# A change to a kernel

A Trainium2 kernel in raw Bass. Each change is traced through the code before it is run; then its result is given, and at the end why.

## The inputs

From the reference program:

~~~python
kernel_name = 'mk_decoder_preln_d1_seqx_r8_e332f2'
~~~

The reference program's inputs, by name, type and shape:

~~~text
x: float32 [64, 128, 128]
ctx_768: float32 [64, 77, 96]
L0_attn_attention_mask: int32 [8, 512]
L0_attn_Wq: float32 [128, 128]
L0_attn_bq: float32 [128]
L0_attn_Wk: float32 [128, 128]
L0_attn_bk: float32 [128]
L0_attn_Wv: float32 [128, 128]
L0_attn_bv: float32 [128]
L0_attn_Wd: float32 [128, 128]
L0_attn_bd: float32 [128]
L0_attn_gamma: float32 [128]
L0_attn_beta: float32 [128]
L0_xattn_Wq: float32 [128, 128]
L0_xattn_bq: float32 [128]
L0_xattn_Wk: float32 [96, 128]
L0_xattn_bk: float32 [128]
L0_xattn_Wv: float32 [96, 128]
L0_xattn_bv: float32 [128]
L0_xattn_Wo: float32 [128, 128]
L0_xattn_bo: float32 [128]
L0_ffn_router_w: float32 [8, 128]
L0_ffn_w1: float32 [8, 128, 512]
L0_ffn_w2: float32 [8, 512, 128]
~~~

## The kernel

This version passes the check below. Parts that the changes do not touch are left out, as marked.

~~~python
from contextlib import ExitStack
import concourse.bass as bass
from concourse import mybir
F32 = mybir.dt.float32
I32 = mybir.dt.int32
U32 = mybir.dt.uint32
ALU = mybir.AluOpType
ACT = mybir.ActivationFunctionType
AX = mybir.AxisListType
ds = bass.ds
P = 128
NB = 64
T = 4
NG = NB // T
NH, HD = 16, 8
HG = 4
NK, CK = 77, 96
E, F = 8, 512
FC = F // P
CAP = max(1, int(1.25 * NB * P / E * 2))
B = 2
BLK = B * P
REG = CAP + BLK
NREG = 2 * E
EMPTY = NREG * REG
NBLK = NB // B + E
ROW = P + 3
BIG = float(1 << 20)
CLAMP = 10000.0
SCALE = HD ** -0.5
EPS = 1e-5
EPS_ATTN, EPS_ATTN_LN = 1e-6, 1e-12
V_BQ, V_BK, V_BV, V_BD, V_GAMMA, V_BETA, V_BQ2, V_BK2, V_BV2, V_BO2 = range(10)
NV = 10
W_Q, W_K, W_V, W_D, W_Q2, W_O2 = range(6)
USES = [("xnT", "L"), ("aoT", "R"), ("xn2T", "M"), ("q", "L"), ("x2", "R"), ("kp0", "L"), ("kp1", "L"),
# ... lines 37 to 39 left out
LAG = {"N": -1, "L": 0, "M": 1, "X": 2, "R": 3, "W": 4, "V": 5}
def runs(stage, i):
    return not isinstance(i, int) or 0 <= i - LAG[stage] < NG
def use_of(name, i):
    at = [n for n, _ in USES].index(name)
    bank = at % 2
    mine = [s for n, s in USES[bank::2]]
    if isinstance(i, int):
        before = sum(min(max(i - LAG[s], 0), NG) for s in mine)
    else:
        before = i * len(mine) - sum(LAG[s] for s in mine)
    return bank, before + sum(1 for n, s in USES[bank:at:2] if runs(s, i))
def decoder_layer(nc, x, ctxT, wA, wC, wr, w1, w2, vrow, vcol, out, expert_rows, y_rows):
    with ExitStack() as ctx:
        def sb(name, shape, dt=F32):
            return ctx.enter_context(nc.sbuf_tensor(name, shape, dt))
        def sem(name):
            return ctx.enter_context(nc.semaphore(name))
# ... lines 58 to 66 left out
        before = sb("before", [P, P])
# ... lines 68 to 74 left out
        tok_i = sb("tok_i", [P, NB], I32)
        e_i = sb("e_i", [P, 3, 2, E], I32)
        e_f = sb("e_f", [P, 3, 2, E])
        j_i = sb("j_i", [P, 1], I32)
        j_f = sb("j_f", [P, 1])
        zeros = sb("zeros", [P, 1024])
        tail = sb("tail", [P, B, ROW])
        xs = sb("xs", [P, NB, P])
        st = sb("st", [P, T, 6])
        mv = sb("mv", [P, T, 2])
        rs = sb("rs", [P, T])
        shift = sb("shift", [P, T])
        xn = sb("xn", [P, T, P])
        xb_xbeta = sb("xb_xbeta", [P, 2 * T, P])
        xb, xbeta = xb_xbeta[:, 0:T], xb_xbeta[:, T:2 * T]
        xnT = sb("xnT", [P, T * P])
        eq = sb("eq", [P, T * P])
        rq = sb("rq", [P, T * P])
        qT = sb("qT", [P, T * P])
        kvb = sb("kvb", [P, T, 2 * P + 1])
        ek = sb("ek", [P, T, P])
        rk = sb("rk", [P, T, P])
# ... lines 97 to 107 left out
        x1, hg = x1_hg[:, 0:T], x1_hg[:, T:2 * T]
# ... lines 109 to 127 left out
        mv3 = sb("mv3", [P, T, 2])
        rs3 = sb("rs3", [P, T])
        xn3 = sb("xn3", [P, T, P])
        row = sb("row", [P, T, ROW])
        xn3T = sb("xn3T", [P, T * P])
        lgT = sb("lgT", [E, T * P])
        lg = sb("lg", [P, T, E])
        top = sb("top", [P, 2, T])
        hot = sb("hot", [P, T, 2, E])
        hot_kept = sb("hot_kept", [P, T, 2, E])
        eg_kept = sb("eg_kept", [P, T])
        tie = sb("tie", [P, T, E])
        tiem = sb("tiem", [P, T])
        low = sb("low", [P, T, E])
        gap = sb("gap", [P, T])
        eg = sb("eg", [P, T])
        eg1 = sb("eg1", [P, T])
        carry = sb("carry", [P, T + 1, 2 * E])
        rank = sb("rank", [P, 2, T, 2 * E])
        pos = sb("pos", [P, T, 2 * E])
# ... lines 148 to 151 left out
        slot = sb("slot", [P, T * 2], U32)
# ... lines 153 to 175 left out
        bank = [ctx.enter_context(nc.psum_tensor(f"bank{m}", [P, 512], F32)) for m in range(2)]
        S = ctx.enter_context(nc.psum_tensor("S", [P, HG, 512], F32))
        PT = [ctx.enter_context(nc.psum_tensor(f"PT{m}", [P, 512], F32)) for m in range(2)]
# ... lines 179 to 187 left out
        xn_ready, xb_ready, xbeta_ready = sem("xn_ready"), sem("xb_ready"), sem("xbeta_ready")
# ... lines 189 to 192 left out
        hn_ready, hg_part, hg_ready, x1_ready, x1_kept = (sem("hn_ready"), sem("hg_part"), sem("hg_ready"),
                                                          sem("x1_ready"), sem("x1_kept"))
        stats2, moments2, rs2_part, rs2_ready = sem("stats2"), sem("moments2"), sem("rs2_part"), sem("rs2_ready")
        xn2_ready = sem("xn2_ready")
        kblk_ready, scored = sem("kblk_ready"), sem("scored")
        m_raw, m_clipped, z_ready, z_clipped, p_ready = (sem("m_raw"), sem("m_clipped"), sem("z_ready"),
                                                         sem("z_clipped"), sem("p_ready"))
        pt_filled, pt_freed, rd_ready = sem("pt_filled"), sem("pt_freed"), sem("rd_ready")
        stats3, moments3, rs3_part, rs3_ready = sem("stats3"), sem("moments3"), sem("rs3_part"), sem("rs3_ready")
        xn3_ready, chosen, placed, eg_ready, sent = (sem("xn3_ready"), sem("chosen"), sem("placed"),
                                                     sem("eg_ready"), sem("sent"))
        kept, routed = sem("kept"), sem("routed")
        ranked, ranks_read, row_filled = sem("ranked"), sem("ranks_read"), sem("row_filled")
        table_steps, tails_known, tails_in = sem("table_steps"), sem("tails_known"), sem("tails_in")
        tab_ready, tabT_filled, tables_ready = sem("tab_ready"), sem("tabT_filled"), sem("tables_ready")
        w1_ready, w2_ready = ([sem(f"{name}{m}") for m in range(4)] for name in ("w1_ready", "w2_ready"))
        xt_in, xt_used, meta_ready, xtT_ready, h_filled, hT_ready, yT_filled, yT_ready, y_filled, ys_ready, \
            y_sent = ([sem(f"{name}{m}") for m in range(4)] for name in (
                "xt_in", "xt_used", "meta_ready", "xtT_ready", "h_filled", "hT_ready", "yT_filled", "yT_ready",
                "y_filled", "ys_ready", "y_sent"))
        y_in, y_added, out_ready, out_stored = ([sem(f"{name}{m}") for m in range(2)] for name in (
            "y_in", "y_added", "out_ready", "out_stored"))
        CLEARS = 2 * NB * P // (P * 8) + 1
        block = ctx.enter_context(nc.Block())
        CHOOSE, PLACE = 13, 16
        def bc(ap, axis, n):
            ap = ap.unsqueeze(axis)
            shape = list(ap.shape)
            shape[axis] = n
            return ap.broadcast_to(shape)
        def group(t, g):
            return t[:, ds(g * T, T), :] if not isinstance(g, int) else t[:, g * T:(g + 1) * T, :]
        def tile_of(g):
            return lambda b: (xs[:, g * T + b, :] if isinstance(g, int)
                              else xs[:, ds(g * T + b, 1), :].rearrange("p a h -> p (a h)"))
        def wait_apart(eng, sem, count):
            if not isinstance(count, int):
                count = eng.to_reg(count)
            eng.wait_ge(consts, 5)
            eng.wait_ge(sem, count)
        def iterations(eng, body):
            for i in range(LAG["V"] + 1):
                body(i)
            with eng.Fori(LAG["V"] + 1, NG - 1) as i:
                body(i)
            for i in range(NG - 1, NG + LAG["V"]):
                body(i)
        def write_tails(sp):
            sp.wait_ge(tails_known, 1)
            sp.wait_ge(sent, NG * T * 2 * 16)
            for r in range(NREG):
                at = sp.value_load(tail_i[0:1, r:r + 1], min_val=0, max_val=EMPTY - BLK)
                sp.dma_start(expert_rows[ds(at, BLK), :].rearrange("(p a) r -> p a r", a=B), tail[:]).then_inc(tails_in, 16)
        def ffn(eng, body, last):
            for k in range(2):
                for step in range(8):
                    body(k, step // 4, step % 4)
                with eng.Fori(2, NBLK // 4) as r:
                    for u in range(4):
                        body(k, r, u)
                for u in range(last):
                    body(k, NBLK // 4, u)
        def block_at(k, r, u, lag):
            if isinstance(r, int) and not 0 <= 4 * r + u - lag < NBLK:
                return None
            return (u - lag) % 4, k * (NBLK // 4) + r + (u - lag) // 4, r * 4 + (u - lag)
        def block_before(slot, used, back):
            at, n = (slot - back) % 4, used + (slot - back) // 4
            return None if isinstance(n, int) and n < 0 else (at, n)
        def entry(row, j):
            return tab_i[row:row + 1, j:j + 1] if isinstance(j, int) else tab_i[row:row + 1, ds(j, 1)]
        def ffn_load(sp):
# ... lines 265 to 267 left out
            def body(k, r, u):
                t = block_at(k, r, u, 0)
                if t is None:
                    return
                slot, used, j = t
                if not (isinstance(used, int) and used == 0):
                    sp.wait_ge(xt_used[slot], used)
                    sp.wait_ge(meta_ready[slot], used)
                at = sp.value_load(entry(k, j), min_val=0, max_val=EMPTY)
                sp.dma_start(xt[:, slot], expert_rows[ds(at, BLK), :].rearrange("(p a) r -> p a r", a=B))\
                  .then_inc(xt_in[slot], 16)
# ... lines 279 to 284 left out
            def body(k, r, u):
                t = block_at(k, r, u, 0)
                if t is not None:
                    slot, used, _ = t
                    pe.wait_ge(xt_in[slot], (used + 1) * 16)
                    p = block_before(slot, used, 2)
                    if p is not None:
                        pe.wait_ge(xtT_ready[p[0]], p[1] + 1)
                    for a in range(B):
                        ins = pe.transpose(bank[slot % 2][:, a * P:(a + 1) * P], xt[:, slot, a, 0:P], ident[:])
                    ins.then_inc(xt_used[slot], 1)
                t = block_at(k, r, u, 1)
                if t is not None:
                    slot, used, _ = t
                    pe.wait_ge(w1_ready[slot], used + 1)
                    pe.wait_ge(xtT_ready[slot], used + 1)
                    p = block_before(slot, used, 2)
                    if p is not None:
                        pe.wait_ge(hT_ready[p[0]], p[1] + 1)
                    for c in range(FC):
                        ins = pe.matmul(S[:, 2 * (slot % 2) + c // 2, (c % 2) * BLK:(c % 2 + 1) * BLK],
                                        w1_e[:, slot % 2, c * P:(c + 1) * P], xtT[:, slot % 2, :], start=True, stop=True)
                    ins.then_inc(h_filled[slot], 1)
                t = block_at(k, r, u, 2)
                if t is not None:
                    slot, used, _ = t
                    pe.wait_ge(w2_ready[slot], used + 1)
                    pe.wait_ge(hT_ready[slot], used + 1)
                    p = block_before(slot, used, 2)
                    if p is not None:
                        pe.wait_ge(ys_ready[p[0]], p[1] + 1)
                    for c in range(FC):
                        ins = pe.matmul(PT[slot % 2][:, 0:BLK], w2_e[:, slot % 2, c * P:(c + 1) * P],
                                        hT[:, slot % 2, c * BLK:(c + 1) * BLK], start=(c == 0), stop=(c == FC - 1))
                    ins.then_inc(yT_filled[slot], 1)
                t = block_at(k, r, u, 3)
                if t is not None:
                    slot, used, _ = t
                    pe.wait_ge(yT_ready[slot], used + 1)
                    for a in range(B):
                        ins = pe.transpose(PT[slot % 2][:, BLK + a * P:BLK + (a + 1) * P],
                                           yT[:, slot % 2, a * P:(a + 1) * P], ident[:])
                    ins.then_inc(y_filled[slot], 1)
            ffn(pe, body, 3)
        def ffn_vector(dve):
            def body(k, r, u):
                t = block_at(k, r, u, 0)
                if t is not None:
                    slot, used, j = t
                    e = dve.value_load(entry(2 + k, j), min_val=0, max_val=E - 1)
                    p = block_before(slot, used, 2)
                    if p is not None:
                        wait_apart(dve, h_filled[p[0]], p[1] + 1)
                    dve.tensor_copy(w1_e[:, slot % 2, :], w1_s[:, ds(e * F, F)]).then_inc(w1_ready[slot], 1)
                    dve.wait_ge(xt_in[slot], (used + 1) * 16)
                    if not (isinstance(used, int) and used == 0):
                        dve.wait_ge(ys_ready[slot], used)
                    dve.tensor_copy(meta[:, slot], xt[:, slot, :, P:ROW]).then_inc(meta_ready[slot], 1)
                    dve.wait_ge(xt_used[slot], used + 1)
                    dve.tensor_copy(xtT[:, slot % 2, :], bank[slot % 2][:, 0:BLK]).then_inc(xtT_ready[slot], 1)
                t = block_at(k, r, u, 2)
                if t is not None:
                    slot, used, _ = t
                    dve.wait_ge(yT_filled[slot], used + 1)
                    dve.tensor_copy(yT[:, slot % 2, :], PT[slot % 2][:, 0:BLK]).then_inc(yT_ready[slot], 1)
                t = block_at(k, r, u, 3)
                if t is not None:
                    slot, used, _ = t
                    if not (isinstance(used, int) and used == 0):
                        dve.wait_ge(y_sent[slot], used * B * 16)
                    dve.tensor_copy(yt[:, slot, :], meta[:, slot, :, 0].bitcast(I32))
                    dve.wait_ge(y_filled[slot], used + 1)
                    for a in range(B):
                        ins = dve.tensor_scalar(ys[:, slot, a, :], PT[slot % 2][:, BLK + a * P:BLK + (a + 1) * P],
                                                meta[:, slot, a, 1 + k:2 + k], None, ALU.mult)
                    ins.then_inc(ys_ready[slot], 1)
# ... lines 361 to 363 left out
        def ffn_scalar(act):
            def body(k, r, u):
                t = block_at(k, r, u, 1)
                if t is not None:
                    slot, used, j = t
                    e = act.value_load(entry(2 + k, j), min_val=0, max_val=E - 1)
                    p = block_before(slot, used, 2)
                    if p is not None:
                        wait_apart(act, yT_filled[p[0]], p[1] + 1)
                    act.copy(w2_e[:, slot % 2, :], w2_s[:, ds(e * (FC * P), FC * P)]).then_inc(w2_ready[slot], 1)
                    act.wait_ge(h_filled[slot], used + 1)
                    q = 2 * (slot % 2)
                    act.activation(hT[:, slot % 2, :], S[:, q:q + 2, :].rearrange("p q c -> p (q c)"), ACT.Gelu)\
                       .then_inc(hT_ready[slot], 1)
# ... lines 378 to 380 left out
        def ffn_scatter(pool):
            def body(k, r, u):
                t = block_at(k, r, u, 3)
                if t is not None:
                    slot, used, _ = t
                    wait_apart(pool, ys_ready[slot], used + 1)
                    for a in range(B):
                        pool.indirect_dma_start(
                            out=y_rows[k], out_offset=bass.IndirectOffsetOnAxis(ap=yt[:, slot, a:a + 1], axis=0),
                            in_=ys[:, slot, a, :], in_offset=None,
                            bounds_check=NB * P - 1, oob_is_err=False).then_inc(y_sent[slot], 16)
            ffn(pool, body, 3)
        def make_tables(dve):
            done = [0]
            def step(ins):
                ins.then_inc(table_steps, 1)
                done[0] += 1
                dve.wait_ge(table_steps, done[0])
            step(dve.tensor_scalar(cnt[:], carry[:, 0, :], float(CAP), None, ALU.min))
            step(dve.tensor_tensor(tail_f[:], cnt[:], e_f[:, 0].rearrange("p k e -> p (k e)"), ALU.add))
            dve.tensor_scalar(tail_i[:], tail_f[:], 1.0, None, ALU.add).then_inc(tails_known, 1)
            step(dve.tensor_scalar(cnt_i[:], cnt[:], float(BLK - 1), None, ALU.add))
            step(dve.tensor_scalar(cnt_i[:], cnt_i[:], BLK.bit_length() - 1, None, ALU.arith_shift_right))
# ... lines 404 to 421 left out
        def load_y(sp):
            for slot in range(4):
                sp.wait_ge(y_sent[slot], 2 * (NBLK // 4) * B * 16)
            def body(r, u):
                if not (isinstance(r, int) and r == 0):
                    sp.wait_ge(y_added[u], r)
                g = r * 2 + u
                for k in range(2):
                    src = (y_rows[k][g * T * P:(g + 1) * T * P] if isinstance(g, int)
                           else y_rows[k][ds(g * (T * P), T * P)])
                    sp.dma_start(yb[:, u, k], src.rearrange("(b s) h -> s b h", s=P)).then_inc(y_in[u], 16)
            halves(sp, body)
        def halves(eng, body):
            for u in range(2):
                body(0, u)
            with eng.Fori(1, NG // 2) as r:
                for u in range(2):
                    body(r, u)
        def combine(dve):
            def body(r, u):
                dve.wait_ge(y_in[u], (r + 1) * 32)
                if not (isinstance(r, int) and r == 0):
                    dve.wait_ge(out_stored[u], r * 16)
                dve.tensor_tensor(ob[:, u], yb[:, u, 0], yb[:, u, 1], ALU.add).then_inc(y_added[u], 1)
                dve.wait_ge(y_added[u], r + 1)
                dve.tensor_tensor(ob[:, u], ob[:, u], group(xs, r * 2 + u), ALU.add).then_inc(out_ready[u], 1)
            halves(dve, body)
        def store_out(act):
            def body(r, u):
                g = r * 2 + u
                act.wait_ge(out_ready[u], r + 1)
                dst = out[g * T:(g + 1) * T] if isinstance(g, int) else out[ds(g * T, T)]
                act.dma_start(dst.rearrange("b s h -> s b h"), ob[:, u]).then_inc(out_stored[u], 16)
            halves(act, body)
            for u in range(2):
                act.wait_ge(out_stored[u], NG // 2 * 16)
        @block.tensor
        def _(pe):
# ... lines 460 to 463 left out
            def begin(name, i):
                m, u = use_of(name, i)
                if not (isinstance(u, int) and u == 0):
                    pe.wait_ge(freed[m], u)
                return bank[m], filled[m]
            def scores(g, b, quadrants=range(HG)):
                n = g * T + b
                pe.wait_ge(kblk_ready, n + 1)
                for q in quadrants:
                    if not (isinstance(n, int) and n == 0):
                        pe.wait_ge(z_ready, n * 4 - 3 + q)
                    ins = pe.matmul(S[:, q, 0:HG * NK], q2[32 * q:32 * q + 32, b * P:(b + 1) * P],
                                    kblk[32 * q:32 * q + 32, b].rearrange("p h k -> p (h k)"),
                                    start=True, stop=True)
                    if q % 2:
                        ins.then_inc(scored, 1)
            def transposes(g, b, c):
                n = g * T + b
                if not (isinstance(n, int) and n == 0 and c < 2):
                    pe.wait_ge(pt_freed, n * 4 + c - 1)
                for h in range(HG):
                    at = (c * HG + h) * NK
                    ins = pe.transpose(PT[c % 2][0:NK, h * P:(h + 1) * P], z[:, b % 2, at:at + NK], ident[:])
                ins.then_inc(pt_filled, 1)
            def weights_T(g, b):
                pe.wait_ge(p_ready, g * T + b + 1)
                transposes(g, b, 0)
                transposes(g, b, 1)
# ... lines 492 to 504 left out
            def output_T(g, b, i):
                m, u = use_of(f"pv{b}", i)
                pe.wait_ge(freed[m], u + 1)
                dst, done = begin(f"pvT{b}", i)
                for half in range(2):
                    ins = pe.transpose(dst[:, half * P:(half + 1) * P], pvs[:, b % 2, half * P:(half + 1) * P],
                                       ident[:])
                ins.then_inc(done, 1)
            def each_tile(name, i, lhsT, rhs, width=P, tiles=range(T)):
                dst, done = begin(name, i)
                for n, b in enumerate(tiles):
                    ins = pe.matmul(dst[:, n * width:(n + 1) * width], lhsT(b), rhs(b), start=True, stop=True)
                ins.then_inc(done, 1)
            def transpose_tiles(name, i, src):
                dst, done = begin(name, i)
                for b in range(T):
                    ins = pe.transpose(dst[:, b * P:(b + 1) * P], src(b), ident[:])
                ins.then_inc(done, 1)
            def part(ap):
                return lambda b: ap[:, b * P:(b + 1) * P]
            def body(i):
                L, M, X, R = (runs(stage, i) for stage in "LMXR")
# ... lines 527 to 534 left out
                if X:
                    if not (isinstance(gr, int) and gr < 1):
                        pe.wait_ge(ranks_read, gr)
                    scores(gx, 0, range(2, 4))
                if M:
                    pe.wait_ge(xn2_ready, gm * T + T)
                    transpose_tiles("xn2T", i, lambda b: xn2[:, b, :])
                if L:
# ... lines 543 to 588 left out
                if R:
                    pe.wait_ge(xn3_ready, gr * T + T)
                    transpose_tiles("xn3T", i, lambda b: xn3[:, b, :])
                if X:
                    by_values(gx, 2, i)
                if M:
                    pe.wait_ge(ctx_in, gm * 16 + 16)
                    dst, done = begin("k2T", i)
                    pe.matmul(dst[:, 0:T * NK], wC_s[:, 0], cg[:], start=True, stop=True).then_inc(done, 1)
# ... lines 598 to 606 left out
                if R:
                    m, u = use_of("lgT", i)
                    pe.wait_ge(z_ready, (gx * T + T) * 4 if X else NB * 4)
                    wait_apart(pe, freed[m], u + 1)
                    for b in range(T):
# ... lines 612 to 626 left out
                if R:
                    pe.wait_ge(chosen, (gr + 1) * CHOOSE)
                    if not (isinstance(gr, int) and gr == 0):
                        pe.wait_ge(ranks_read, gr)
                    flat = hot[:].rearrange("p b k e -> p (b k e)")
                    pe.matmul(ranks[:, 0:T * 2 * E], before[:], flat, start=True, stop=True)
# ... lines 633 to 635 left out
            def keys_and_values(i, half):
                each_tile(f"kp{half}", i, part(xnT), lambda b: wA_s[:, W_K:W_V + 1].rearrange("p a h -> p (a h)"),
                          width=2 * P, tiles=range(2 * half, 2 * half + 2))
            def numerators(i, half):
                m, u = use_of(f"kv{half}", i)
                pe.wait_ge(freed[m], u + 1)
                each_tile(f"nd{half}", i, part(qT), lambda b: kvm[:, b, :], width=P + NH,
                          tiles=range(2 * half, 2 * half + 2))
# ... lines 644 to 648 left out
        def _(sp):
            sp.dma_start(vb[:], vrow.unsqueeze(0).broadcast_to([P, NV, P])).then_inc(weights_in, 16)
            sp.dma_start(vc[:], vcol).then_inc(weights_in, 16)
            sp.dma_start(wA_s[:], wA).then_inc(weights_in, 16)
            sp.dma_start(wC_s[:], wC).then_inc(weights_in, 16)
            sp.dma_start(wr_s[:], wr).then_inc(weights_in, 16)
            def load_x(g):
                if not (isinstance(g, int) and g == 0):
                    sp.wait_ge(x_in, g * 16)
                src = x[ds(g * T, T)] if not isinstance(g, int) else x[g * T:(g + 1) * T]
                sp.dma_start(group(xs, g), src.rearrange("b s h -> s b h")).then_inc(x_in, 16)
            def load_ctx(g):
                c = T * NK
                if not (isinstance(g, int) and g == 0):
                    b, n = use_of("v2", g - 1 + LAG["M"])
                    sp.wait_ge(filled[b], n + 1)
                src = ctxT[:, ds(g * c, c)] if not isinstance(g, int) else ctxT[:, g * c:(g + 1) * c]
                sp.dma_start(cg[:], src).then_inc(ctx_in, 16)
            load_x(0)
            load_ctx(0)
            load_x(1)
            sp.dma_start(w1_s[:], w1).then_inc(ffn_in, 16)
            sp.dma_start(w2_s[:], w2).then_inc(ffn_in, 16)
            load_x(2)
            load_ctx(1)
            load_x(3)
            load_ctx(2)
            with sp.Fori(3, NG - 1) as g:
                load_x(g + 1)
                load_ctx(g)
            load_ctx(NG - 1)
            write_tails(sp)
            ffn_load(sp)
            load_y(sp)
        @block.scalar
        def _(act):
# ... lines 685 to 695 left out
            def empty(dst, name, i, cols=512, rows=P, **kw):
                b, n = use_of(name, i)
                act.wait_ge(filled[b], n + 1)
                if kw:
                    act.activation(dst, bank[b][0:rows, 0:cols], ACT.Identity, **kw).then_inc(freed[b], 1)
                else:
                    act.copy(dst, bank[b][0:rows, 0:cols]).then_inc(freed[b], 1)
            def normal(dst, src, rs, shift, rs_ready, ready, g):
                act.wait_ge(rs_ready, 2 * g + 2)
                for b in range(T):
                    act.activation(dst(b), src(b), ACT.Identity, bias=shift[:, b:b + 1], scale=rs[:, b:b + 1])\
                       .then_inc(ready, 1)
            def exponentials(g, b):
                n = g * T + b
                act.wait_ge(z_clipped, n + 1)
                act.activation(z[:, b % 2, :], z[:, b % 2, :], ACT.Exp).then_inc(p_ready, 1)
            def weights_T(g, b, quadrants):
                n = g * T + b
                for c in quadrants:
                    act.wait_ge(pt_filled, n * 4 + c + 1)
                    act.copy(pT[:, b % 2, c * 512:(c + 1) * 512], PT[c % 2][0:NK, :]).then_inc(pt_freed, 1)
            def products(b, i):
                empty(pvs[:, b % 2, :], f"pv{b}", i, cols=2 * P)
            def body(i):
                N, L, M, X, R, W = (runs(stage, i) for stage in "NLMXRW")
# ... lines 721 to 745 left out
                if W:
                    if not (isinstance(gw, int) and gw == 0):
                        act.wait_ge(sent, gw * (T * 2 * 16))
                    act.copy(row[:, :, 0:P], xn3[:]).then_inc(row_filled, 1)
                if X:
                    exponentials(gx, 1)
                    weights_T(gx, 1, range(2))
                if L:
                    empty(cT[:], "cT", i)
                if X:
                    weights_T(gx, 1, range(2, 4))
                    products(1, i)
                    exponentials(gx, 2)
                    weights_T(gx, 2, range(2))
                if R:
                    empty(xn3T[:], "xn3T", i)
                if X:
                    weights_T(gx, 2, range(2, 4))
                    products(2, i)
                if M:
                    empty(k2[:], "k2T", i, cols=T * NK, bias=vc[:, V_BK2:V_BK2 + 1])
                if X:
# ... lines 768 to 780 left out
                if R:
                    act.wait_ge(chosen, (gr + 1) * CHOOSE)
                    act.activation(eg[:], gap[:], ACT.Exp).then_inc(eg_ready, 1)
                if M:
                    m, u = use_of("v2", i)
# ... lines 786 to 791 left out
            act.wait_ge(x_in, 16)
            normal(lambda b: xn[:, b, :], tile_of(0), rs, shift, rs_ready, xn_ready, 0)
            iterations(act, body)
            ffn_scalar(act)
            store_out(act)
        @block.gpsimd
        def _(pool):
            pool.memset(ones[:], 1.0).then_inc(consts, 1)
            pool.memset(expo[:], -0.5)
            pool.memset(zeros[:], 0.0)
            pool.memset(tail[:], 0.0)
            pool.memset(carry[:], 0.0)
            pool.memset(ident[:], 0.0)
            pool.memset(before[:], 1.0)
            pool.memset(bmask[:], 1.0)
            pool.iota(tok_i[:], pattern=[[P, NB]], base=0, channel_multiplier=1)
            pool.iota(e_i[:, 0], pattern=[[E * REG, 2], [REG, E]], base=-1, channel_multiplier=0)
            pool.iota(e_i[:, 1], pattern=[[0, 2], [-1, E]], base=E, channel_multiplier=0)
            pool.iota(e_i[:, 2], pattern=[[0, 2], [1, E]], base=0, channel_multiplier=0)
# ... lines 811 to 829 left out
            pool.tensor_copy(j_f[:], j_i[:]).then_inc(consts, 1)
            def inverse_root(dst, mv, eps, moments, part, ready, g, shift=None):
                wait_apart(pool, moments, g * T + T)
                if shift is not None:
                    pool.tensor_scalar(shift[:], mv[:, :, 0], -1.0, None, ALU.mult)
                pool.tensor_scalar(dst[:], mv[:, :, 1], eps, None, ALU.add).then_inc(part, 1)
                pool.wait_ge(part, g + 1)
                pool.tensor_tensor(dst[:], dst[:], expo[:], ALU.pow).then_inc(ready, 1)
                if shift is not None:
                    pool.wait_ge(ready, 2 * g + 1)
                    pool.tensor_tensor(shift[:], shift[:], dst[:], ALU.mult).then_inc(ready, 1)
            pool.wait_ge(weights_in, 80)
            pool.wait_ge(hmask_ready, 2)
            pool.wait_ge(bo_ready, 1)
            def body(i):
                N, L, M, R, V = (runs(stage, i) for stage in "NLMRV")
                gm, gr, gv = (i - LAG[stage] for stage in "MRV")
                if V:
                    pool.wait_ge(row_filled, gv + 1)
                    wait_apart(pool, placed, (gv + 1) * PLACE)
                    for b in range(T):
                        for k in range(2):
                            pool.indirect_dma_start(
                                out=expert_rows, out_offset=bass.IndirectOffsetOnAxis(
                                    ap=slot[:, b * 2 + k:b * 2 + k + 1], axis=0),
                                in_=row[:, b, :], in_offset=None,
                                bounds_check=EMPTY - 1, oob_is_err=False).then_inc(sent, 16)
                if L:
                    pool.wait_ge(xn_ready, i * T + T)
                    pool.tensor_tensor(xb[:], xn[:], bc(vb[:, V_BD], 1, T), ALU.add).then_inc(xb_ready, 1)
                    pool.tensor_tensor(xbeta[:], group(xs, i), bc(vb[:, V_BETA], 1, T), ALU.add)\
                        .then_inc(xbeta_ready, 1)
                if R:
                    inverse_root(rs3, mv3, EPS, moments3, rs3_part, rs3_ready, gr)
                if L:
                    inverse_root(hrs, hmv, EPS_ATTN_LN, hmoments, hrs_part, hrs_ready, i)
                    pool.wait_ge(hn_ready, i * T + T)
                    pool.tensor_tensor(hg[:], hn[:], bc(vb[:, V_GAMMA], 1, T), ALU.mult).then_inc(hg_ready, 1)
                if N:
                    inverse_root(rs, mv, EPS, moments, rs_part, rs_ready, i + 1, shift)
                if L:
                    inverse_root(rs2, mv2, EPS, moments2, rs2_part, rs2_ready, i)
                if M:
                    m, u = use_of("k2T", i)
                    pool.wait_ge(freed[m], u + 1)
                    for b in range(T):
                        pool.tensor_tensor(kblk[:, b], bc(k2[:, b * NK:(b + 1) * NK], 1, HG),
                                           bc(hmask[:], 2, NK), ALU.mult).then_inc(kblk_ready, 1)
                if L:
                    wait_apart(pool, x1_ready, i + 1)
                    pool.tensor_tensor(group(xs, i), x1[:], bc(bo_all[:], 1, T), ALU.add).then_inc(x1_kept, 1)
            inverse_root(rs, mv, EPS, moments, rs_part, rs_ready, 0, shift)
            iterations(pool, body)
            ffn_scatter(pool)
        @block.vector
        def _(dve):
            dve.wait_ge(consts, 5)
            dve.tensor_reduce(hmask[:], bmask[:].rearrange("p (q j d) -> p j q d", q=HG, d=HD)[:, :, :, 0],
                              AX.X, ALU.add).then_inc(hmask_ready, 1)
            dve.tensor_copy(hmask16[:], bmask[:].rearrange("p (h d) -> p h d", d=HD)[:, :, 0]).then_inc(hmask_ready, 1)
            dve.wait_ge(hmask_ready, 2)
            dve.wait_ge(bo_filled, 1)
            dve.tensor_tensor(bo_all[:], PT[0][:, 0:P], vb[:, V_BO2], ALU.add).then_inc(bo_ready, 1)
            def moments_of(src, st, mv, sem_stats, sem_moments, g):
                for b in range(T):
                    dve.bn_stats(st[:, b, :], src(b)).then_inc(sem_stats, 1)
                for b in range(T):
                    wait_apart(dve, sem_stats, g * T + b + 1)
                    dve.bn_aggr(mv[:, b, :], st[:, b, :]).then_inc(sem_moments, 1)
            def normal(dst, src, mv, rs, rs_ready, ready, g):
                dve.wait_ge(rs_ready, g + 1)
                for b in range(T):
                    dve.tensor_scalar(dst(b), src(b), mv[:, b, 0:1], rs[:, b:b + 1], ALU.subtract, ALU.mult)\
                       .then_inc(ready, 1)
            def softmax_shift(g, b):
                n = g * T + b
                for half in range(2):
                    qs = slice(2 * half, 2 * half + 2)
                    dve.wait_ge(scored, n * 2 + half + 1)
                    dve.tensor_reduce(mraw[:, half, :].rearrange("p (q h) -> p q h", q=2),
                                      S[:, qs, 0:HG * NK].rearrange("p q (h k) -> p q h k", k=NK),
                                      AX.X, ALU.max).then_inc(m_raw, 1)
                dve.wait_ge(m_raw, n * 2 + 2)
                dve.tensor_scalar(mclip[:], mraw[:], CLAMP, -CLAMP, ALU.min, ALU.max).then_inc(m_clipped, 1)
                dve.wait_ge(m_clipped, n + 1)
                if not (isinstance(n, int) and n < 2):
                    dve.wait_ge(pt_filled, n * 4 - 4)
                for q in range(HG):
                    c = q * HG * NK
                    dve.scalar_tensor_tensor(
                        out=z[:, b % 2, c:c + HG * NK].rearrange("p (h k) -> p h k", k=NK),
                        in0=S[:, q, 0:HG * NK].rearrange("p (h k) -> p h k", k=NK),
                        scalar=-CLAMP, in1=bc(mclip[:, q // 2, (q % 2) * HG:(q % 2 + 1) * HG], 2, NK),
                        op0=ALU.max, op1=ALU.subtract).then_inc(z_ready, 1)
                dve.wait_ge(z_ready, n * 4 + 4)
                dve.tensor_scalar(z[:, b % 2, :], z[:, b % 2, :], 0.0, None, ALU.min).then_inc(z_clipped, 1)
            def softmax_divide(g, b, i):
                n = g * T + b
                m, u = use_of(f"pvT{b}", i)
                pv = bank[m][:, 0:2 * P].rearrange("p (q c) -> p q c", c=64)
                dve.wait_ge(filled[m], u + 1)
                dve.reciprocal(rd[:], pv[:, :, 32:32 + HG]).then_inc(rd_ready, 1)
                dve.wait_ge(rd_ready, n + 1)
                dve.tensor_tensor(ao[:, b, :].rearrange("p (q j d) -> p q j d", j=HG, d=HD),
                                  pv[:, :, 0:32].rearrange("p q (j d) -> p q j d", d=HD),
                                  bc(rd[:], 3, HD), ALU.mult).then_inc(freed[m], 1)
            def choose(g, i):
                done = [0]
                def step(ins):
                    ins.then_inc(chosen, 1)
                    done[0] += 1
                def settle():
                    dve.wait_ge(chosen, g * CHOOSE + done[0])
                dve.wait_ge(routed, g + 1)
                step(dve.tensor_copy(lg[:], logits.rearrange("p (b e) -> p b e", e=E)))
# ... lines 945 to 963 left out
                step(dve.tensor_tensor(gap[:], top[:, 1, :], top[:, 0, :], ALU.subtract))
                assert done[0] == CHOOSE
            def place(g):
                done = [0]
                def step(ins):
                    ins.then_inc(placed, 1)
                    done[0] += 1
                def settle():
                    dve.wait_ge(placed, g * PLACE + done[0])
                if not (isinstance(g, int) and g == 0):
                    dve.wait_ge(sent, g * (T * 2 * 16))
                dve.wait_ge(kept, g + 1)
                step(dve.tensor_scalar(eg1[:], eg_kept[:], 1.0, None, ALU.add))
                settle()
                step(dve.reciprocal(row[:, :, P + 1], eg1[:]))
                settle()
                step(dve.tensor_tensor(row[:, :, P + 2], eg_kept[:], row[:, :, P + 1], ALU.mult))
                toks = tok_i[:, g * T:(g + 1) * T] if isinstance(g, int) else tok_i[:, ds(g * T, T)]
                step(dve.tensor_copy(row[:, :, P].bitcast(I32), toks))
                wait_apart(dve, ranks_read, g + 1)
                for b in range(T):
                    if b:
                        settle()
                    step(dve.tensor_tensor(carry[:, b + 1, :], carry[:, b, :], rank[:, 1, b, :], ALU.add))
                settle()
                step(dve.tensor_tensor(pos[:], rank[:, 0], carry[:, 0:T, :], ALU.add))
                settle()
                step(dve.tensor_copy(carry[:, 0, :], carry[:, T, :]))
                hot8 = hot_kept[:].rearrange("p b k e -> p (b k) e")
                step(dve.tensor_tensor(pick[:, 0], hot8, pos[:].rearrange("p b (k e) -> p (b k) e", k=2), ALU.mult))
                step(dve.tensor_tensor(pick[:, 1].rearrange("p (b k) e -> p b (k e)", k=2),
                                       hot_kept[:].rearrange("p b k e -> p b (k e)"),
                                       bc(e_f[:, 0].rearrange("p k e -> p (k e)"), 1, T), ALU.mult))
                settle()
                step(dve.tensor_reduce(sel[:], pick[:], AX.X, ALU.add))
                settle()
                step(dve.tensor_scalar(over[:], sel[:, 0], float(CAP), BIG, ALU.is_gt, ALU.mult))
                step(dve.tensor_tensor(slot_f[:], sel[:, 0], sel[:, 1], ALU.add))
                settle()
                step(dve.tensor_tensor(slot[:], slot_f[:], over[:], ALU.add))
                assert done[0] == PLACE
            def body(i):
                N, L, X, R, W = (runs(stage, i) for stage in "NLXRW")
                gx, gr, gw = (i - LAG[stage] for stage in "XRW")
                if X:
                    softmax_shift(gx, 0)
                if R:
                    m, u = use_of("x2", i)
                    dve.wait_ge(filled[m], u + 1)
                    dve.wait_ge(x1_kept, gr + 1)
                    dve.tensor_tensor(group(xs, gr), bank[m][:].rearrange("p (b h) -> p b h", b=T),
                                      group(xs, gr), ALU.add).then_inc(freed[m], 1)
                if L:
                    for half in range(2):
                        m, u = use_of(f"kp{half}", i)
                        dve.wait_ge(filled[m], u + 1)
                        dve.tensor_tensor(kvb[:, 2 * half:2 * half + 2, 0:2 * P],
                                          bank[m][:].rearrange("p (b h) -> p b h", b=2),
                                          bc(vb[:, V_BK:V_BV + 1].rearrange("p a h -> p (a h)"), 1, 2),
                                          ALU.add).then_inc(freed[m], 1)
                    dve.wait_ge(eq_ready, i + 1)
                    m, u = use_of("q", i)
# ... lines 1026 to 1046 left out
                if X:
                    softmax_divide(gx, 0, i)
                if R:
                    m, u = use_of("x2", i)
                    wait_apart(dve, freed[m], u + 1)
                    moments_of(tile_of(gr), st3, mv3, stats3, moments3, gr)
                if L:
                    attention_divide(i, 0)
                    attention_divide(i, 1)
                if R:
                    if not (isinstance(gr, int) and gr == 0):
                        dve.wait_ge(row_filled, gr)
                    normal(lambda b: xn3[:, b, :], tile_of(gr), mv3, rs3, rs3_ready, xn3_ready, gr)
                if X:
                    softmax_shift(gx, 2)
                if L:
                    m, u = use_of("hs", i)
                    dve.wait_ge(filled[m], u + 1)
                    dve.wait_ge(xb_ready, i + 1)
                    dve.tensor_tensor(hs[:], bank[m][:].rearrange("p (b h) -> p b h", b=T), xb[:], ALU.add)\
                       .then_inc(freed[m], 1)
                    wait_apart(dve, freed[m], u + 1)
# ... lines 1069 to 1072 left out
                    softmax_shift(gx, 3)
                if L:
                    normal(lambda b: hn[:, b, :], lambda b: hs[:, b, :], hmv, hrs, hrs_ready, hn_ready, i)
                if X:
                    softmax_divide(gx, 2, i)
                if N:
                    wait_apart(dve, x_in, (i + 1) * 16 + 16)
                    moments_of(tile_of(i + 1), st, mv, stats, moments, i + 1)
                if L:
                    dve.wait_ge(hg_ready, i + 1)
                    dve.wait_ge(xbeta_ready, i + 1)
                    dve.tensor_tensor(x1[:], hg[:], xbeta[:], ALU.add).then_inc(x1_ready, 1)
                    wait_apart(dve, x1_ready, i + 1)
                    moments_of(lambda b: x1[:, b, :], st2, mv2, stats2, moments2, i)
                if R:
                    choose(gr, i)
                if L:
                    normal(lambda b: xn2[:, b, :], lambda b: x1[:, b, :], mv2, rs2, rs2_ready, xn2_ready, i)
                if W:
                    place(gw)
                if R:
                    if W:
                        wait_apart(dve, placed, (gw + 1) * PLACE)
                    dve.wait_ge(chosen, (gr + 1) * CHOOSE)
                    dve.tensor_copy(hot_kept[:], hot[:])
                    dve.wait_ge(eg_ready, gr + 1)
                    dve.tensor_copy(eg_kept[:], eg[:]).then_inc(kept, 1)
                    dve.wait_ge(ranked, gr + 1)
                    dve.tensor_copy(rank[:].rearrange("p a b e -> p (a b e)"), ranks).then_inc(ranks_read, 1)
                if X:
                    softmax_divide(gx, 3, i)
            def attention_divide(i, half):
                m, u = use_of(f"nd{half}", i)
                pair = slice(2 * half, 2 * half + 2)
                got = bank[m][:, 0:2 * (P + NH)].rearrange("p (b h) -> p b h", b=2)
                dve.wait_ge(filled[m], u + 1)
                dve.reciprocal(rdn[:, pair, :], got[:, :, P:P + NH]).then_inc(rdn_ready, 1)
                dve.wait_ge(rdn_ready, i * 2 + half + 1)
                dve.tensor_tensor(cx[:, pair, :].rearrange("p b (h d) -> p b h d", d=HD),
                                  got[:, :, 0:P].rearrange("p b (h d) -> p b h d", d=HD),
                                  bc(rdn[:, pair, :], 3, HD), ALU.mult).then_inc(freed[m], 1)
            dve.wait_ge(x_in, 16)
            moments_of(tile_of(0), st, mv, stats, moments, 0)
# ... lines 1116 to 1119 left out
def kernel(**inputs):
# ... lines 1121 to 1124 left out
    A, C, M = "L0_attn_", "L0_xattn_", "L0_ffn_"
# ... lines 1126 to 1140 left out
    args = [nc.dram_tensor(k, v.shape, F32, kind="ExternalInput").ap() for k, v in arrays.items()]
    out = nc.dram_tensor("out", [NB, P, P], F32, kind="ExternalOutput").ap()
    expert_rows = nc.dram_tensor("expert_rows", [EMPTY + BLK, ROW], F32, kind="Internal").ap()
    y_rows = [nc.dram_tensor(f"y_rows{k}", [NB * P, P], F32, kind="Internal").ap() for k in range(2)]
# ... lines 1145 to 1148 left out
~~~

## The check

Each version is built for the chip and then run in the instruction-level simulator with its race detector on. The run must end, and the outputs must be finite and agree with the reference within bounds. A version can fail by a data race, a semaphore race, a deadlock, NaN or inf, wrong values, a read of memory that it has not written, or a refusal by the build. The simulator fills memory that was never written with NaN and refuses most reads of bytes that still belong to an earlier tile.

## Change 1, to the kernel above

~~~diff
--- before.py
+++ after.py
@@ -84,6 +84,7 @@
         mv = sb("mv", [P, T, 2])
         rs = sb("rs", [P, T])
         shift = sb("shift", [P, T])
+        shift3 = sb("shift3", [P, T])
         xn = sb("xn", [P, T, P])
         xb_xbeta = sb("xb_xbeta", [P, 2 * T, P])
         xb, xbeta = xb_xbeta[:, 0:T], xb_xbeta[:, T:2 * T]
@@ -135,7 +136,7 @@
         top = sb("top", [P, 2, T])
         hot = sb("hot", [P, T, 2, E])
         hot_kept = sb("hot_kept", [P, T, 2, E])
-        eg_kept = sb("eg_kept", [P, T])
+        minus = sb("minus", [P, T])
         tie = sb("tie", [P, T, E])
         tiem = sb("tiem", [P, T])
         low = sb("low", [P, T, E])
@@ -201,6 +202,7 @@
         stats3, moments3, rs3_part, rs3_ready = sem("stats3"), sem("moments3"), sem("rs3_part"), sem("rs3_ready")
         xn3_ready, chosen, placed, eg_ready, sent = (sem("xn3_ready"), sem("chosen"), sem("placed"),
                                                      sem("eg_ready"), sem("sent"))
+        gate_steps = sem("gate_steps")
         kept, routed = sem("kept"), sem("routed")
         ranked, ranks_read, row_filled = sem("ranked"), sem("ranks_read"), sem("row_filled")
         table_steps, tails_known, tails_in = sem("table_steps"), sem("tails_known"), sem("tails_in")
@@ -214,7 +216,7 @@
             "y_in", "y_added", "out_ready", "out_stored"))
         CLEARS = 2 * NB * P // (P * 8) + 1
         block = ctx.enter_context(nc.Block())
-        CHOOSE, PLACE = 13, 16
+        CHOOSE, PLACE = 13, 12
         def bc(ap, axis, n):
             ap = ap.unsqueeze(axis)
             shape = list(ap.shape)
@@ -755,6 +757,11 @@
                 if X:
                     weights_T(gx, 1, range(2, 4))
                     products(1, i)
+                if R:
+                    if W:
+                        act.wait_ge(row_filled, gr)
+                    normal(lambda b: xn3[:, b, :], tile_of(gr), rs3, shift3, rs3_ready, xn3_ready, gr)
+                if X:
                     exponentials(gx, 2)
                     weights_T(gx, 2, range(2))
                 if R:
@@ -798,6 +805,7 @@
         def _(pool):
             pool.memset(ones[:], 1.0).then_inc(consts, 1)
             pool.memset(expo[:], -0.5)
+            pool.memset(minus[:], -1.0)
             pool.memset(zeros[:], 0.0)
             pool.memset(tail[:], 0.0)
             pool.memset(carry[:], 0.0)
@@ -842,9 +850,10 @@
             pool.wait_ge(hmask_ready, 2)
             pool.wait_ge(bo_ready, 1)
             def body(i):
-                N, L, M, R, V = (runs(stage, i) for stage in "NLMRV")
-                gm, gr, gv = (i - LAG[stage] for stage in "MRV")
+                N, L, M, R, W, V = (runs(stage, i) for stage in "NLMRWV")
+                gm, gr, gw, gv = (i - LAG[stage] for stage in "MRWV")
                 if V:
+                    pool.wait_ge(gate_steps, gv * 3 + 3)
                     pool.wait_ge(row_filled, gv + 1)
                     wait_apart(pool, placed, (gv + 1) * PLACE)
                     for b in range(T):
@@ -859,12 +868,25 @@
                     pool.tensor_tensor(xb[:], xn[:], bc(vb[:, V_BD], 1, T), ALU.add).then_inc(xb_ready, 1)
                     pool.tensor_tensor(xbeta[:], group(xs, i), bc(vb[:, V_BETA], 1, T), ALU.add)\
                         .then_inc(xbeta_ready, 1)
-                if R:
-                    inverse_root(rs3, mv3, EPS, moments3, rs3_part, rs3_ready, gr)
+                if W:
+                    wait_apart(pool, eg_ready, gw + 1)
+                    pool.tensor_scalar(eg1[:], eg[:], 1.0, None, ALU.add).then_inc(gate_steps, 1)
+                    if V:
+                        pool.wait_ge(sent, gw * (T * 2 * 16))
+                    pool.wait_ge(gate_steps, gw * 3 + 1)
+                    pool.tensor_tensor(row[:, :, P + 1], eg1[:], minus[:], ALU.pow).then_inc(gate_steps, 1)
+                    pool.tensor_copy(row[:, :, P].bitcast(I32),
+                                     tok_i[:, gw * T:(gw + 1) * T] if isinstance(gw, int) else tok_i[:, ds(gw * T, T)])
+                    pool.wait_ge(gate_steps, gw * 3 + 2)
+                    pool.tensor_tensor(row[:, :, P + 2], eg[:], row[:, :, P + 1], ALU.mult).then_inc(gate_steps, 1)
+                if R:
+                    inverse_root(rs3, mv3, EPS, moments3, rs3_part, rs3_ready, gr, shift3)
                 if L:
                     inverse_root(hrs, hmv, EPS_ATTN_LN, hmoments, hrs_part, hrs_ready, i)
                     pool.wait_ge(hn_ready, i * T + T)
                     pool.tensor_tensor(hg[:], hn[:], bc(vb[:, V_GAMMA], 1, T), ALU.mult).then_inc(hg_ready, 1)
+                    pool.wait_ge(hg_ready, i + 1)
+                    pool.tensor_tensor(x1[:], hg[:], xbeta[:], ALU.add).then_inc(x1_ready, 1)
                 if N:
                     inverse_root(rs, mv, EPS, moments, rs_part, rs_ready, i + 1, shift)
                 if L:
@@ -970,16 +992,6 @@
                     done[0] += 1
                 def settle():
                     dve.wait_ge(placed, g * PLACE + done[0])
-                if not (isinstance(g, int) and g == 0):
-                    dve.wait_ge(sent, g * (T * 2 * 16))
-                dve.wait_ge(kept, g + 1)
-                step(dve.tensor_scalar(eg1[:], eg_kept[:], 1.0, None, ALU.add))
-                settle()
-                step(dve.reciprocal(row[:, :, P + 1], eg1[:]))
-                settle()
-                step(dve.tensor_tensor(row[:, :, P + 2], eg_kept[:], row[:, :, P + 1], ALU.mult))
-                toks = tok_i[:, g * T:(g + 1) * T] if isinstance(g, int) else tok_i[:, ds(g * T, T)]
-                step(dve.tensor_copy(row[:, :, P].bitcast(I32), toks))
                 wait_apart(dve, ranks_read, g + 1)
                 for b in range(T):
                     if b:
@@ -988,12 +1000,13 @@
                 settle()
                 step(dve.tensor_tensor(pos[:], rank[:, 0], carry[:, 0:T, :], ALU.add))
                 settle()
-                step(dve.tensor_copy(carry[:, 0, :], carry[:, T, :]))
                 hot8 = hot_kept[:].rearrange("p b k e -> p (b k) e")
+                wait_apart(dve, kept, g + 1)
                 step(dve.tensor_tensor(pick[:, 0], hot8, pos[:].rearrange("p b (k e) -> p (b k) e", k=2), ALU.mult))
                 step(dve.tensor_tensor(pick[:, 1].rearrange("p (b k) e -> p b (k e)", k=2),
                                        hot_kept[:].rearrange("p b k e -> p b (k e)"),
                                        bc(e_f[:, 0].rearrange("p k e -> p (k e)"), 1, T), ALU.mult))
+                step(dve.tensor_copy(carry[:, 0, :], carry[:, T, :]))
                 settle()
                 step(dve.tensor_reduce(sel[:], pick[:], AX.X, ALU.add))
                 settle()
@@ -1053,10 +1066,6 @@
                 if L:
                     attention_divide(i, 0)
                     attention_divide(i, 1)
-                if R:
-                    if not (isinstance(gr, int) and gr == 0):
-                        dve.wait_ge(row_filled, gr)
-                    normal(lambda b: xn3[:, b, :], tile_of(gr), mv3, rs3, rs3_ready, xn3_ready, gr)
                 if X:
                     softmax_shift(gx, 2)
                 if L:
@@ -1079,9 +1088,6 @@
                     wait_apart(dve, x_in, (i + 1) * 16 + 16)
                     moments_of(tile_of(i + 1), st, mv, stats, moments, i + 1)
                 if L:
-                    dve.wait_ge(hg_ready, i + 1)
-                    dve.wait_ge(xbeta_ready, i + 1)
-                    dve.tensor_tensor(x1[:], hg[:], xbeta[:], ALU.add).then_inc(x1_ready, 1)
                     wait_apart(dve, x1_ready, i + 1)
                     moments_of(lambda b: x1[:, b, :], st2, mv2, stats2, moments2, i)
                 if R:
@@ -1094,9 +1100,7 @@
                     if W:
                         wait_apart(dve, placed, (gw + 1) * PLACE)
                     dve.wait_ge(chosen, (gr + 1) * CHOOSE)
-                    dve.tensor_copy(hot_kept[:], hot[:])
-                    dve.wait_ge(eg_ready, gr + 1)
-                    dve.tensor_copy(eg_kept[:], eg[:]).then_inc(kept, 1)
+                    dve.tensor_copy(hot_kept[:], hot[:]).then_inc(kept, 1)
                     dve.wait_ge(ranked, gr + 1)
                     dve.tensor_copy(rank[:].rearrange("p a b e -> p (a b e)"), ranks).then_inc(ranks_read, 1)
                 if X:
~~~

### Trace

1. The diff, hunk by hunk.
 - `shift3` [P,T] is added; `eg_kept` becomes `minus` [P,T]; semaphore `gate_steps` is new; `PLACE` goes 16 to 12.
 - ScalarE `body`: `normal` into `xn3` after `products(1, i)`, with a `row_filled` wait.
 - Pool: `minus` memset; a `gate_steps` wait in V; a W block writing `eg1` and `row` columns P, P+1, P+2; `rs3` with `shift3`; `x1` now written by Pool.
 - `place`: the `sent` wait, the `kept` wait and four steps leave; `kept` returns lower down; the `carry[:, 0]` copy moves.
 - VectorE `body`: `xn3` normal, the `x1` add with its two waits, and the `eg_kept` copy with its `eg_ready` wait are removed; `kept` moves to the `hot_kept` copy.

2. Space and counts. `shift3` adds 16 bytes per partition, and `minus` takes the place of `eg_kept`. `place` now steps 4 carry adds, `pos` (5), two picks (7), the carry copy (8), `sel` (9), `over` (10), `slot_f` (11) and `slot` (12), so `PLACE` = 12 holds. `carry[:, 0]` is rewritten after the settle that follows `pos`, its last reader, and after the last carry add.

3. `rs3_ready` now gains 2 per group. ScalarE's `normal` waits `2 * g + 2`, and `inverse_root` itself waits `2 * g + 1` before its shift multiply. Group 0 gives 2, group 7 gives 16, group 15 gives 32. The bias is -mean*rs, so scale and bias reproduce (x-mean)*rs. The operands are [P,1] fp32 in SBUF, legal for ScalarE.

4. `xn3` overwrite: does ScalarE write group gr while the row copy of gw = gr-1 still reads it? `act.wait_ge(row_filled, gr)` needs gw+1 = gr copies. At i=3 W is false and there is no earlier group. The PE transposes of the earlier group precede ScalarE's own `empty(xn3T...)` one trip before. Both readers are finished.

5. Is `mv3` overwritten too early, since VectorE no longer waits for `rs3_ready`? Its `choose` waits `routed, g + 1`; those logits come through `xn3T` from `xn3`, which waited for `rs3_ready`. The next `moments_of` into `mv3` comes a trip after that `choose`. The same chain protects `rs3` and `shift3`, and `gap` against ScalarE's `Exp` of the previous trip, which ScalarE issued before its next `xn3`. The Trainium skill's PSUM page calls the ScalarE, VectorE and GpSimd queues strict FIFO.

6. `x1` on Pool. `hg_ready, i + 1` comes from an instruction after `xbeta` on the same queue, and each core works on its own partitions. VectorE's earlier readers of `x1` (`moments_of` and the `xn2` normal of trip i-1) precede its `hn` normal of trip i, and Pool waits for `hn_ready, i * T + T`. `x1_ready` still counts one per trip.

7. Pool's W block. `eg1` is covered by `gate_steps` gw*3+1, and `row[P+1]` by gw*3+2. V at gv waits gv*3+3, the end of the previous trip's block: 3 at i=5, 45 at i=19, 48 at i=20. The token copy precedes the last multiply on the same queue. `eg` is rewritten by ScalarE only after `normal` saw `rs3_ready`, and Pool issues `rs3` after the `eg` reads. `minus` is filled at the start of the queue; fp32 `pow` on Pool has the same form as with `expo`. The block waits `sent, gw * 128` before touching `row`; V of the same trip (gv = gw-1) brings `sent` to exactly gw*128.

8. Deadlock. Pool in trip i needs `eg_ready`, `placed` and `row_filled` from trip i-1, and `moments3` from VectorE, whose printed place is before `attention_divide`. ScalarE reaches `normal` after `products(1)`, and PE reaches its `xn3T` transposes before `by_values(gx, 2, i)`. No cycle appears in the printed lines.

9. The removed block of `place` took `dve.wait_ge(sent, g * (T * 2 * 16))` with it. That wait covered `row`, now written elsewhere, but also `slot`, still written by `step(dve.tensor_tensor(slot[:], slot_f[:], over[:], ALU.add))`. Pool's scatters use `ap=slot[:, b * 2 + k:b * 2 + k + 1]`. Does anything else hold VectorE's write of group gw behind the scatters of group gw-1?

10. A middle trip, i=10: gw=6, gr=7, gv=5. VectorE runs `choose(7)` before `place(6)`. `choose` waits `routed` 8, which needs `xn3` of group 7, which ScalarE writes only after its row copy waited `sent` 6*128 = 768. Those are all scatters up to gv=5. The write is therefore ordered while R runs, that is up to i=18 (gr=15, gw=14).

11. The last W trip, i=19: gw=15, gv=14, gr=16. `runs` gives false for N, L, M, X and R. VectorE's body reduces to `place(15)`. Its waits, apart from the `consts` 5 of `wait_apart`, are `ranks_read` 16 and `kept` 16, both raised by VectorE itself in trip 18, and its own `placed` counts. None involves `sent`.

12. Pool in trip 19 starts V for gv=14 after `placed` 15*12 = 180, `row_filled` 15 and `gate_steps` 45, then issues eight scatters reading the indices of group 14 from `slot`. VectorE passed 180 in trip 18, then copied `hot_kept` and `rank`, and moved straight into `place(15)`, whose twelfth step overwrites `slot`. In trip 18 its last outside waits are `chosen` and `ranked`, and neither depends on V of trip 19. The old wait demanded 15*128 = 1920 here. Now the index reads and the VectorE write are unordered. The hidden stretch of this `body` sits before `attention_divide`, between an L block and an X block; `place` itself is printed whole.

13. Weighing. All steady trips are ordered through `choose`; the drain trip i=19 is not. The write of `slot` for group 15 against the scatter reads of group 14 is a data race on SBUF, on every schedule as far as ordering goes. If the timing loses, rows would also land in wrong slots, but the race report would come first. The forecast is a data race.

Verdict before the run: it fails with a data race (chance of passing: 7 in 100).

### Result

The version failed with a data race.

~~~text
RaceCondition: Single-core race (core 0)
WRITE(slot) without proper synchronization with prior op READ(slot) that updates sent to 1808, but this WRITE only waited on sent >= 1792.
Prior Instruction I-6167 :  PL DMACopy out=[dt.float32@expert_rows_set:[[131, 45312], [1, 131]]] in=[dt.float32@row_set:[[524, 128], [1, 131]], dt.uint32@slot_set:[[8, 128], [1, 1]], R[Pool_val_45055_6165]] queue=qPoolDynamic mode=Copy oob_is_err=False cce_op=AluOpType.bypass single_packet=False ant_dge_precooked=False  update:S[sent]+=16
Current Instruction I-8581 : DVE TensorTensor wait:S[placed]>=191 out=[dt.uint32@slot_set:[[8, 128], [1, 8]]] in=[dt.float32@slot_f_set:[[8, 128], [1, 8]], dt.float32@over_set:[[8, 128], [1, 8]]] op=AluOpType.add  update:S[placed]++1
~~~

## Trying a fix

Steps 9 to 12 found this fault. The READ taking `sent` to 1808 is the first scatter of group 14; the WRITE at `placed` 191 is the last step of `place(15)`, ordered only behind 1792. It needs 15*128 = 1920, so the removed wait returns to `place`.

~~~diff
--- before.py
+++ after.py
@@ -993,4 +993,6 @@
                 def settle():
                     dve.wait_ge(placed, g * PLACE + done[0])
+                if not (isinstance(g, int) and g == 0):
+                    dve.wait_ge(sent, g * (T * 2 * 16))
                 wait_apart(dve, ranks_read, g + 1)
                 for b in range(T):
~~~

Each write of `slot` for group g now follows all scatters through group g-1, drain trip included. Those scatters open Pool's body of the same trip and need only `placed`, `row_filled` and `gate_steps` from the trip before, so no cycle arises. No count or space changes. The run had already reached `place(15)`, which leaves mainly the final values and the expert phase as places for a hidden second fault. Chance of passing: 91 in 100.

The patched version passed the check.

The run confirms that the restored wait removes the reported race and that the rest of the change passes with it; the patched version was not run on a chip. The patch cures the fault but adds more order than needed: in trip 19 the eleven steps of `place(15)` before the `slot` write also wait for group 14's scatters. The wait could stand directly before that write.

## Why change 1 failed

The deciding rule, that a VectorE write must be ordered after the completion of an earlier DMA read of the same bytes, is the message's. Before the change, the `sent` wait in `place` supplied that order for `slot` in every trip, whether or not R ran. The Trainium skill's architecture page calls unsynchronised concurrent access to the same memory a real hazard, so a chip could scatter rows of group 14 to wrong slots (not run).

The trace in hindsight. Steps 9 to 12 decided it: the lost wait, the cover by `choose` up to trip 18, and the drain trip.

Step 12 is false twice. "its last outside waits are `chosen` and `ranked`": `chosen` is raised by VectorE's own `step`, so of the two only `ranked` is outside. "The hidden stretch of this `body` sits before `attention_divide`": a second stretch is left out after the `hs` wait, ahead of `softmax_shift(gx, 3)`. Neither changes the finding.

Step 8 rests partly on left-out lines; the patched version shows that the rest of the change completes in the simulator.

To carry over. When a wait is removed, alone or with a block that moves to another engine, list every buffer it protected, and test each remaining indirect order in every trip, the drain trips included, where the stage that supplies it may no longer run.
